# Residual 3x3 convolution after group normalisation, by Winograd transform along rows

A Trainium2 kernel in raw Bass, and a series of changes to it. Each change is traced through the code, then its result is given.

Images go in pairs: tiles A and B hold 128 channels of one image each, and R holds the remaining 64 channels of both. The scalar engine sums x and normalises it. The vector engine forms the Winograd points, which are split into fp16 high and low parts, and the sync engine stacks those of R by DMA. Per step `j` and tile `t` the PE fills three PSUM banks, in one of two groups chosen by `g_par`; the scalar engine scales bank 0 into `m13`, and the vector engine's `form_halves`, `combine`, `add_x` and `finish` use `m13` and banks 1 and 2 to add the convolution into x in place, before the sync engine stores it. Counting semaphores order all of this, and a starting credit of 2 on `finished` lets the PE run two units ahead.

## The reference

~~~python
import numpy as np
import jax
import jax.numpy as jnp
def _softmax(x, axis=-1):
    return jax.nn.softmax(x, axis=axis)
def _gelu(x):
    return jax.nn.gelu(x, approximate=True)
def _silu(x):
    return jax.nn.silu(x)
def _sigmoid(x):
    return jax.nn.sigmoid(x)
def _layernorm(x, axis=-1, eps=1e-5):
    m = jnp.mean(x, axis=axis, keepdims=True)
    v = jnp.var(x, axis=axis, keepdims=True)
    return (x - m) / jnp.sqrt(v + eps)
def _scatter_add(tgt, idx, src, axis=0):
    return tgt.at[idx].add(src)
def _segment_sum(src, seg, n):
    return jax.ops.segment_sum(src, seg, n)
kernel_name = 'mk_conv_preact_d1_conv_nchw192_834165'
def setup_inputs(seed: int = 0):
    np.random.seed(seed)
    _w = jnp.asarray
    def _rec_inputs():
        import jax
        import jax.numpy as jnp
        _gk = jax.random.key(seed)
        x = -0.000357 + 1 * jax.random.normal(jax.random.fold_in(_gk, 1), (32, 192, 56, 56), jnp.float32)
        return x
    x = _rec_inputs()
    def _L0_conv_setup():
        import jax, jax.numpy as jnp
        import numpy as np
        B, CIN, H, W = (32, 192, 56, 56)
        COUT, K, PAD, STRIDE = (192, 3, 1, 1)
        key = jax.random.key(seed)
        k1, k2 = jax.random.split(key, 2)
        x = jax.random.normal(k1, (B, CIN, H, W), dtype=jnp.float32)
        weight = jax.random.normal(k2, (COUT, CIN * K * K), dtype=jnp.float32) * 0.02
        bias = jnp.zeros((COUT,), dtype=jnp.float32)
        return {'x': x, 'weight': weight, 'bias': bias}
    _L0_conv_all = _L0_conv_setup()
    _L0_conv_in = {k: v for k, v in _L0_conv_all.items() if k in ('weight', 'bias', )}
    del _L0_conv_all
    return {
        "x": x,
        "L0_conv_weight": _L0_conv_in["weight"],
        "L0_conv_bias": _L0_conv_in["bias"],
    }
def reference(x, L0_conv_weight, L0_conv_bias):
    import jax
    import jax.numpy as jnp
    def _L0_conv_ref(x, weight, bias):
        import jax, jax.numpy as jnp
        import numpy as np
        B, CIN, H, W = (32, 192, 56, 56)
        COUT, K, PAD, STRIDE = (192, 3, 1, 1)
        xp = jnp.pad(x, ((0, 0), (0, 0), (PAD, PAD), (PAD, PAD)))
        Bn, C, Hp, Wp = xp.shape
        Ho = (Hp - K) // STRIDE + 1
        Wo = (Wp - K) // STRIDE + 1
        patches = jnp.stack([xp[:, :, i:i + Ho * STRIDE:STRIDE, j:j + Wo * STRIDE:STRIDE] for i in range(K) for j in range(K)], axis=2)
        cols = patches.reshape(Bn, C * K * K, Ho * Wo)
        out = jnp.einsum('bkl,ok->bol', cols, weight) + bias[None, :, None]
        return out.reshape(Bn, COUT, Ho, Wo)
    def _gn(v, G=32, eps=1e-5):
        B_, C_, H_, W_ = v.shape
        g = v.reshape(B_, G, C_ // G, H_, W_)
        m = jnp.mean(g, axis=(2, 3, 4), keepdims=True)
        s = jnp.var(g, axis=(2, 3, 4), keepdims=True)
        return ((g - m) / jnp.sqrt(s + eps)).reshape(v.shape)
    def _ln_c(v, eps=1e-6):
        m = jnp.mean(v, axis=1, keepdims=True)
        s = jnp.var(v, axis=1, keepdims=True)
        return (v - m) / jnp.sqrt(s + eps)
    def _ln_t(v, eps=1e-5):
        m = jnp.mean(v, axis=-1, keepdims=True)
        s = jnp.var(v, axis=-1, keepdims=True)
        return (v - m) / jnp.sqrt(s + eps)
    def _to_tokens(v):
        B_, C_, H_, W_ = v.shape
        return v.reshape(B_, C_, H_ * W_).transpose(0, 2, 1)
    def _from_tokens(t, like):
        B_, C_, H_, W_ = like.shape
        return t.transpose(0, 2, 1).reshape(B_, C_, H_, W_)
    x = x + _L0_conv_ref(_gn(x), L0_conv_weight, L0_conv_bias)
    return x
_drawn_inputs = setup_inputs
def setup_inputs(seed=0):
    import zlib
    import numpy as np
    out = dict(_drawn_inputs(seed))
    spreads = {'L0_conv_bias': (0.0, 0.1)}
    factors = {}
    for name, (base, spread) in spreads.items():
        noise = np.random.default_rng([zlib.crc32(name.encode()), seed]).standard_normal(out[name].shape)
        drawn = base * np.exp(spread * noise) if base else spread * noise
        out[name] = jnp.asarray(drawn.astype(out[name].dtype))
    for name, factor in factors.items():
        out[name] = (out[name] * factor).astype(out[name].dtype)
    return out
~~~

## The kernel

This version passes the check below.

~~~python
from contextlib import ExitStack
import numpy as np
import concourse.bass as bass
from concourse import mybir
F32 = mybir.dt.float32
F16 = mybir.dt.float16
BF16 = mybir.dt.bfloat16
I32 = mybir.dt.int32
ALU = mybir.AluOpType
ACT = mybir.ActivationFunctionType
AX = mybir.AxisListType
P = 128
IMAGES, CH, H, W = 32, 192, 56, 56
REST = CH - P
GROUPS, EPS = 32, 1e-5
PER_GROUP = CH // GROUPS
KX = 3
TAPS = 3 * KX
PAIRS = IMAGES // 2
OUT = 4
POINTS = OUT + 2
TILES = (4, 4, 3, 3)
STEPS = len(TILES)
FIRST_ROW = [OUT * sum(TILES[:j]) for j in range(STEPS)]
MAXT = max(TILES)
WP = W + 2
assert OUT * sum(TILES) == H
SLOT = {1: 0, 3: 1, 2: 2, 4: 3, 0: 4, 5: 5}
BANKS = POINTS // 2
A, B, R = 0, 1, 2
V_SCALE = 32.0
U_SCALE = 2.0 ** 14
LEAST = 2.0 ** -100
EXPONENT = 0x7F800000
PROLOGUE = [(R, 0), (A, 0), (B, 0), (R, 1)]
LEAD = len(PROLOGUE)
def group_matrices():
    a = np.arange(P) // PER_GROUP
    r = (P + np.arange(P) % REST) // PER_GROUP
    image = np.arange(P) // REST
    aa = a[:, None] == a[None]
    ra = r[:, None] == a[None]
    ar = a[:, None] == r[None]
    rr = (r[:, None] == r[None]) & (image[:, None] == image[None])
    mats = [aa, ra & (image[:, None] == 0), ra & (image[:, None] == 1),
            ar & (image[None] == 0), ar & (image[None] == 1), rr]
    return (np.stack(mats, axis=1) / PER_GROUP).astype(np.float32)
AA, RA0, RA1, AR0, AR1, RR = range(6)
def preact_conv(nc, x, w_rows, w_cols, bias, matrices, identity, out):
    with ExitStack() as ctx:
        def sb(name, shape, dt=F32):
            return ctx.enter_context(nc.sbuf_tensor(name, shape, dt))
        def sem(name):
            return ctx.enter_context(nc.semaphore(name))
        xt = sb("xt", [P, 2, 3, H, W])
        norm = sb("norm", [P, 2, OUT * MAXT + 2, W])
        diff = sb("diff", [P, MAXT, OUT, W])
        quad = sb("quad", [P, MAXT, 2, W])
        v = sb("v", [P, MAXT, POINTS, W])
        va = sb("va", [P, 2, 2, 2, MAXT, POINTS, WP], F16)
        vr = sb("vr", [P, 2, MAXT, POINTS, WP], F16)
        st = sb("st", [P, 2, 2, 2, MAXT, POINTS, WP], F16)
        m13 = sb("m13", [P, 2, 2 * MAXT * W])
        sums = sb("sums", [P, 2, 2 * MAXT * W])
        difs = sb("difs", [P, 2, 2 * MAXT * W])
        part = sb("part", [P, MAXT, OUT, W])
        ua = sb("ua", [P, 2, POINTS, KX, CH], F16)
        ur = sb("ur", [P, POINTS, KX, CH], F16)
        ul = sb("ul", [P, POINTS, CH], F16)
        us = sb("us", [P, POINTS, CH], F16)
        mats = sb("mats", [P, 6, P])
        ident = sb("ident", [P, P])
        ones = sb("ones", [P, P])
        biases = sb("biases", [P, 2])
        unscale = sb("unscale", [P, 2])
        minus = sb("minus", [P, 2])
        scales = sb("scales", [P, 6, 2])
        diag = sb("diag", [P, 2, P])
        row_scale = sb("row_scale", [P, CH])
        unread = sb("unread", [P, H * W], BF16)
        total = sb("total", [P, 3])
        neg_mean = sb("neg_mean", [P, 3])
        squares = sb("squares", [P, 3])
        ch_mean = sb("ch_mean", [P, 3])
        ch_var = sb("ch_var", [P, 3])
        mean = sb("mean", [P, 3])
        dev = sb("dev", [P, 3])
        spread = sb("spread", [P, 3])
        ve = sb("ve", [P, 3])
        sd = sb("sd", [P, 3])
        r0 = sb("r0", [P, 3])
        r1 = sb("r1", [P, 3])
        rstd = sb("rstd", [P, 2, 3])
        shift = sb("shift", [P, 2, 3])
        flat = xt[:, 1, :, :, :].rearrange("p u h w -> p (u h w)")
        WIDE = TAPS * CH
        wr = [flat[:, i * WIDE:(i + 1) * WIDE] for i in (0, 1)]
        wc = [flat[:, i * WIDE:(i + 1) * WIDE].rearrange("p (i k o) -> p i k o", i=3, k=KX)
              for i in (2, 3)]
        FU = POINTS * KX * CH
        assert FU == 2 * WIDE
        u = flat[:, 0:FU].rearrange("p (s k o) -> p s k o", s=POINTS, k=KX)
        low_rest = flat[:, 4 * WIDE:4 * WIDE + FU // 2].bitcast(F16)\
            .rearrange("p (s k o) -> p s k o", s=POINTS, k=KX)
        ps = ctx.enter_context(nc.psum_tensor("ps", [P, 8, 512], F32))
        STAT = 2 * BANKS
        x_loaded = [[sem(f"x_loaded{p}{t}") for t in range(3)] for p in range(2)]
        rows_loaded = sem("rows_loaded")
        cols_loaded = sem("cols_loaded")
        const_loaded = sem("const_loaded")
        cleared = sem("cleared")
        set_dve = sem("set_dve")
        diag_ready = sem("diag_ready")
        spread_out = sem("spread_out")
        weights_ready = sem("weights_ready")
        summed = sem("summed")
        moments_in = sem("moments_in")
        moments_out = sem("moments_out")
        var_ready = sem("var_ready")
        sd_ready = sem("sd_ready")
        stat_dve = sem("stat_dve")
        rstd_ready = sem("rstd_ready")
        sp_passed = sem("sp_passed")
        edged = sem("edged")
        normed = sem("normed")
        diffed = sem("diffed")
        v_ready = sem("v_ready")
        high_ready = sem("high_ready")
        low_ready = [sem(f"low_ready{t}") for t in range(3)]
        stacked = [sem("stacked0"), sem("stacked1")]
        products = sem("products")
        m13_ready = sem("m13_ready")
        halves = sem("halves")
        combined = sem("combined")
        residual = sem("residual")
        finished = sem("finished")
        y_stored = [sem("y_stored0"), sem("y_stored1")]
        STACK_INC = 8 * 16
        UNIT_INC = [16, 16, 32]
        PAIR_STORED = STEPS * sum(UNIT_INC)
        CREDIT = 16
        def outside(j):
            return (j == 0) + (j == STEPS - 1)
        def edges_before(j, t):
            order = [(R, 0), (A, 0), (B, 0), (R, 1), (A, 1), (B, 1), (R, 2), (A, 2), (B, 2), (R, 3), (A, 3), (B, 3)]
            return sum(outside(jj) for _, jj in order[:order.index((t, j)) + 1])
        block = ctx.enter_context(nc.Block())
        @block.sync
        def _(sp):
            def load(first, par):
                for t in (A, B):
                    sp.dma_start(xt[:, par, t], x[bass.ds(first + t, 1), 0:P].rearrange("n c h w -> (n c) h w"))\
                      .then_inc(x_loaded[par][t], 16)
                for i in (0, 1):
                    sp.dma_start(xt[i * REST:(i + 1) * REST, par, R],
                                 x[bass.ds(first + i, 1), P:CH].rearrange("n c h w -> (n c) h w"))\
                      .then_inc(x_loaded[par][R], 16)
            def store(first, par, t, j):
                rows = slice(FIRST_ROW[j], FIRST_ROW[j] + OUT * TILES[j])
                if t != R:
                    sp.dma_start(out[bass.ds(first + t, 1), 0:P, rows].rearrange("n c h w -> (n c) h w"),
                                 xt[:, par, t, rows]).then_inc(y_stored[par], 16)
                else:
                    for i in (0, 1):
                        sp.dma_start(out[bass.ds(first + i, 1), P:CH, rows].rearrange("n c h w -> (n c) h w"),
                                     xt[i * REST:(i + 1) * REST, par, t, rows]).then_inc(y_stored[par], 16)
            def stack(j, sp_):
                n = TILES[j] * POINTS * WP
                for i in (0, 1):
                    mine = slice(i * REST, (i + 1) * REST)
                    high = vr[mine, 0].rearrange("p t s c -> p (t s c)")
                    low = vr[mine, 1].rearrange("p t s c -> p (t s c)")
                    s1 = st[:, sp_, i, 0].rearrange("p t s c -> p (t s c)")
                    s2 = st[:, sp_, i, 1].rearrange("p t s c -> p (t s c)")
                    sp.dma_start(s1[0:REST, 0:n], high[:, 0:n]).then_inc(stacked[sp_], 16)
                    sp.dma_start(s1[REST:P, 0:n], low[:, 0:n]).then_inc(stacked[sp_], 16)
                    sp.dma_start(s2[0:REST, 0:n], high[:, 0:n]).then_inc(stacked[sp_], 16)
                    sp.dma_start(s2[REST:P, 0:n - 1], high[:, 1:n]).then_inc(stacked[sp_], 16)
            sp.dma_start(wr[0], w_rows[0:P]).then_inc(rows_loaded, 16)
            for i in (0, 1):
                sp.dma_start(wr[1][i * REST:(i + 1) * REST], w_rows[P:CH]).then_inc(rows_loaded, 16)
            sp.dma_start(mats[:], matrices).then_inc(const_loaded, 16)
            sp.dma_start(ident[:], identity).then_inc(const_loaded, 16)
            sp.dma_start(biases[:, 0:1], bias[0:P]).then_inc(const_loaded, 16)
            for i in (0, 1):
                sp.dma_start(biases[i * REST:(i + 1) * REST, 1:2], bias[P:CH]).then_inc(const_loaded, 16)
            load(0, 0)
            sp.dma_start(wc[0], w_cols[0:P]).then_inc(cols_loaded, 16)
            for i in (0, 1):
                sp.dma_start(wc[1][i * REST:(i + 1) * REST], w_cols[P:CH]).then_inc(cols_loaded, 16)
            for par in (0, 1):
                sp.sem_inc(y_stored[par], CREDIT)
            for k in (0, 1):
                sp.wait_ge(low_ready[R], k + 1)
                stack(k, k % 2)
            sp.wait_ge(weights_ready, 1)
            def body(m, last=False):
                for par in (0, 1):
                    final = last and par == 1
                    first = 4 * m + 2 * par
                    if not final:
                        sp.wait_ge(y_stored[1 - par], PAIR_STORED * (m + par) + CREDIT)
                        sp.sem_inc(sp_passed, 1)
                        load(first + 2, 1 - par)
                    for j in range(STEPS):
                        k = 8 * m + 4 * par + j
                        for t in (A, B, R):
                            sp.wait_ge(finished, 3 * k + t + 1 + 2)
                            sp.sem_inc(sp_passed, 1)
                            store(first, par, t, j)
                        if not (final and j >= 2):
                            sp.wait_ge(low_ready[R], k + 3)
                            sp.sem_inc(sp_passed, 1)
                            sp.wait_ge(products, 3 * BANKS * (k + 1))
                            stack((j + 2) % STEPS, j % 2)
            with sp.Fori(0, PAIRS // 2 - 1) as m:
                body(m)
            body(PAIRS // 2 - 1, last=True)
            for par in (0, 1):
                sp.wait_ge(y_stored[par], PAIR_STORED * PAIRS // 2 + CREDIT)
        @block.tensor
        def _(pe):
            def average(rnd):
                src = (ch_mean, spread)[rnd]
                terms = [(A, [(AA, A), (RA0, R)]), (B, [(AA, B), (RA1, R)]), (R, [(AR0, A), (AR1, B), (RR, R)])]
                for t, parts in terms:
                    for i, (mat, s) in enumerate(parts):
                        mm = nc.tensor.matmul(ps[:, STAT + rnd, t:t + 1], mats[:, mat], src[:, s:s + 1],
                                              start=(i == 0), stop=(i == len(parts) - 1))
                mm.then_inc(moments_out, 1)
            def bank_of_products(b, g_par, t, j):
                n, kp = TILES[j], j % 2
                images = (t,) if t != R else (0, 1)
                couts = slice(0, P) if t != R else slice(P, CH)
                for s in (2 * b, 2 * b + 1):
                    at_cols = slice((s % 2) * n * W, (s % 2 + 1) * n * W)
                    def parts(i, part, kx):
                        return va[:, kp, i, part, 0:n, s, kx:kx + W]
                    def stacks(i, which, kx):
                        return st[:, kp, i, which, 0:n, s, kx:kx + W]
                    terms = []
                    for kx in range(KX):
                        terms += [(ua[:, 0, s, kx, couts], parts, 0, kx),
                                  (ua[:, 1, s, kx, couts], parts, 0, kx),
                                  (ua[:, 0, s, kx, couts], parts, 1, kx)]
                    terms += [(ur[:, s, kx, couts], stacks, 0, kx) for kx in range(KX)]
                    terms += [(ul[:, s, couts], stacks, 0, KX - 1), (us[:, s, couts], stacks, 1, 0)]
                    for i_term, (lhs, tile_of, which, kx) in enumerate(terms):
                        for i in images:
                            at = slice(0, P) if t != R else slice(i * REST, (i + 1) * REST)
                            mm = nc.tensor.matmul(ps[at, BANKS * g_par + b, at_cols], lhs, tile_of(i, which, kx),
                                                  start=(i_term == 0), stop=(i_term == len(terms) - 1))
                mm.then_inc(products, 1)
            pe.wait_ge(const_loaded, 80)
            pe.wait_ge(cleared, 1)
            pe.wait_ge(diag_ready, 1)
            nc.tensor.matmul(ps[:, 0, 0:P], ones[:], diag[:, 0], start=True, stop=True)
            nc.tensor.matmul(ps[:, 1, 0:REST], ones[0:REST], diag[0:REST, 1, 0:REST], start=True, stop=True)\
              .then_inc(spread_out, 1)
            for rnd in (0, 1):
                pe.wait_ge(moments_in, rnd + 1)
                average(rnd)
            pe.wait_ge(weights_ready, 1)
            def body(n, last=False):
                for j in range(STEPS):
                    k = STEPS * n + j
                    for t in (A, B, R):
                        g_par = (j + t) % 2
                        pe.wait_ge(finished, 3 * k + t + 1)
                        if t != R:
                            pe.wait_ge(low_ready[t], k + 1)
                        if t == A:
                            pe.wait_ge(stacked[j % 2], STACK_INC * (2 * n + j // 2 + 1))
                        for b in range(BANKS):
                            rnd = {(2, A, 1): 0, (2, B, 0): 1}.get((j, t, b))
                            if rnd is not None and not last:
                                pe.wait_ge(moments_in, 2 * n + 3 + rnd)
                                average(rnd)
                            bank_of_products(b, g_par, t, j)
            with pe.Fori(0, PAIRS - 1) as n:
                body(n)
            body(PAIRS - 1, last=True)
        @block.scalar
        def _(act):
            SUM_STEPS = 7
            def x_flat(par, t):
                return xt[:, par, t].rearrange("p h w -> p (h w)")
            def sum_x(p, par, t, m):
                act.wait_ge(x_loaded[par][t], UNIT_INC[t] * (m + 1))
                if not (isinstance(p, int) and p == 0 and t == A):
                    act.wait_ge(summed, SUM_STEPS * p + t)
                nc.scalar.activation(unread[:], x_flat(par, t), ACT.Copy, accum_out=total[:, t:t + 1])\
                  .then_inc(summed, 1)
            def negate_means(p):
                act.wait_ge(summed, SUM_STEPS * p + 3)
                nc.scalar.mul(neg_mean[:], total[:], -1.0 / (H * W)).then_inc(summed, 1)
            def sum_squares(p, par, t):
                act.wait_ge(summed, SUM_STEPS * p + 4 + t)
                nc.scalar.activation(unread[:], x_flat(par, t), ACT.Square, bias=neg_mean[:, t:t + 1],
                                     accum_out=squares[:, t:t + 1]).then_inc(summed, 1)
            def deviation(p):
                act.wait_ge(var_ready, p + 1)
                nc.scalar.activation(sd[:], ve[:], ACT.Sqrt).then_inc(sd_ready, 1)
            def normalise(q_par, t, par, j):
                first, n = FIRST_ROW[j] - 1, OUT * TILES[j] + 2
                top, bottom = max(first, 0), min(first + n, H)
                nc.scalar.activation(norm[:, q_par, top - first:bottom - first], xt[:, par, t, top:bottom],
                                     ACT.Identity, bias=shift[:, par, t:t + 1], scale=rstd[:, par, t:t + 1])\
                  .then_inc(normed, 1)
            def high(q, t, j):
                n = TILES[j]
                act.wait_ge(v_ready, q + 1)
                to = va[:, j % 2, t, 0, 0:n] if t != R else vr[:, 0, 0:n]
                nc.scalar.copy(to[:, :, :, 1:1 + W].rearrange("p t s c -> p (t s) c"),
                               v[:, 0:n].rearrange("p t s c -> p (t s) c")).then_inc(high_ready, 1)
            for t in (A, B, R):
                sum_x(0, 0, t, 0)
            negate_means(0)
            for t in (A, B, R):
                sum_squares(0, 0, t)
            deviation(0)
            act.wait_ge(cleared, 3)
            act.wait_ge(const_loaded, 80)
            act.wait_ge(rstd_ready, 1)
            normalise(0, R, 0, 0)
            following = PROLOGUE[1:] + [(A, 1)]
            for q, (t, k) in enumerate(PROLOGUE):
                if q:
                    act.wait_ge(v_ready, q)
                nt, nk = following[q]
                normalise((q + 1) % 2, nt, 0, nk)
                if (t, k) == (R, 1):
                    act.wait_ge(stacked[0], STACK_INC)
                high(q, t, k)
            act.wait_ge(weights_ready, 1)
            def body(m, last=False):
                for par in (0, 1):
                    final = last and par == 1
                    p, p_par = 2 * m + par + 1, 1 - par
                    for j in range(STEPS):
                        k = 8 * m + 4 * par + j
                        n = TILES[j] * W
                        for t in (A, B, R):
                            g_par = (j + t) % 2
                            c = t // 2
                            act.wait_ge(products, 3 * BANKS * k + BANKS * t + 1)
                            bank = ps[:, BANKS * g_par]
                            nc.scalar.activation(m13[:, g_par, 0:n], bank[:, 0:n], ACT.Identity,
                                                 bias=biases[:, c:c + 1], scale=unscale[:, c:c + 1])
                            nc.scalar.mul(m13[:, g_par, n:2 * n], bank[:, n:2 * n], unscale[:, c:c + 1])\
                              .then_inc(m13_ready, 1)
                            ahead = {A: 1, B: 1, R: 2}[t]
                            if not (final and j + ahead >= STEPS):
                                if t == R:
                                    act.wait_ge(stacked[(j + 1) % 2],
                                                STACK_INC * (4 * m + 2 * par + (j + 1) // 2 + 1))
                                high(LEAD + 3 * k + t, t, (j + ahead) % STEPS)
                            nt, nj = (t + 1) % 3, j + {A: 1, B: 2, R: 2}[t]
                            if (j, t) == (2, B) and not final:
                                act.wait_ge(rstd_ready, p + 1)
                            if not (final and nj >= STEPS):
                                normalise((LEAD + j + t + 1) % 2, nt, (par + nj // STEPS) % 2, nj % STEPS)
                            if final:
                                continue
                            if (j, t) == (0, R):
                                sum_x(p, p_par, A, m + par)
                                sum_x(p, p_par, B, m + par)
                            if (j, t) == (1, A):
                                sum_x(p, p_par, R, m + par)
                                negate_means(p)
                                sum_squares(p, p_par, A)
                            if (j, t) == (1, B):
                                sum_squares(p, p_par, B)
                                sum_squares(p, p_par, R)
                            if (j, t) == (2, A):
                                deviation(p)
            with act.Fori(0, PAIRS // 2 - 1) as m:
                body(m)
            body(PAIRS // 2 - 1, last=True)
        @block.vector
        def _(dve):
            setup_steps = [0]
            def link(ins):
                setup_steps[0] += 1
                ins.then_inc(set_dve, 1)
                dve.wait_ge(set_dve, setup_steps[0])
            CHAIN = 13
            def link_stat(ins, p, i):
                ins.then_inc(stat_dve, 1)
                dve.wait_ge(stat_dve, CHAIN * p + i)
            def channel_moments(p):
                dve.wait_ge(summed, 7 * p + 7)
                link_stat(nc.vector.tensor_scalar(ch_mean[:], neg_mean[:], -1.0, None, ALU.mult), p, 1)
                link_stat(nc.vector.tensor_scalar(ch_var[:], squares[:], 1.0 / (H * W), None, ALU.mult), p, 2)
                dve.sem_inc(moments_in, 1)
            def group_mean(p):
                dve.wait_ge(moments_out, 2 * p + 1)
                link_stat(nc.vector.tensor_copy(mean[:], ps[:, STAT, 0:3]), p, 3)
                link_stat(nc.vector.tensor_tensor(dev[:], ch_mean[:], mean[:], ALU.subtract), p, 4)
                link_stat(nc.vector.tensor_tensor(dev[:], dev[:], dev[:], ALU.mult), p, 5)
                link_stat(nc.vector.tensor_tensor(spread[:], dev[:], ch_var[:], ALU.add), p, 6)
                dve.sem_inc(moments_in, 1)
            def group_var(p):
                dve.wait_ge(moments_out, 2 * p + 2)
                link_stat(nc.vector.tensor_scalar(ve[:], ps[:, STAT + 1, 0:3], EPS, None, ALU.add), p, 7)
                dve.sem_inc(var_ready, 1)
            def group_rstd(p, par):
                dve.wait_ge(sd_ready, p + 1)
                link_stat(nc.vector.reciprocal(r0[:], sd[:]), p, 8)
                link_stat(nc.vector.tensor_tensor(r1[:], ve[:], r0[:], ALU.mult), p, 9)
                link_stat(nc.vector.scalar_tensor_tensor(r1[:], r1[:], -0.5, r0[:], ALU.mult, ALU.mult), p, 10)
                link_stat(nc.vector.tensor_scalar(r1[:], r1[:], V_SCALE, 1.5 * V_SCALE, ALU.mult, ALU.add), p, 11)
                link_stat(nc.vector.tensor_tensor(rstd[:, par], r0[:], r1[:], ALU.mult), p, 12)
                link_stat(nc.vector.scalar_tensor_tensor(shift[:, par], mean[:], -1.0, rstd[:, par],
                                                         ALU.mult, ALU.mult), p, 13)
                dve.sem_inc(rstd_ready, 1)
            def set_edges(q_par, j):
                if j == 0:
                    nc.vector.memset(norm[:, q_par, 0], 0.0).then_inc(edged, 1)
                if j == STEPS - 1:
                    nc.vector.memset(norm[:, q_par, OUT * TILES[j] + 1], 0.0).then_inc(edged, 1)
            def differences(q, q_par, j, p, t):
                n = TILES[j]
                dve.wait_ge(normed, q + 1)
                if outside(j):
                    dve.wait_ge(edged, 6 * p + edges_before(j, t))
                g = norm[:, q_par]
                nc.vector.tensor_tensor(diff[:, 0:n].rearrange("p t i c -> p (t i c)"),
                                        g[:, 2:OUT * n + 2].rearrange("p h c -> p (h c)"),
                                        g[:, 0:OUT * n].rearrange("p h c -> p (h c)"), ALU.subtract)
                d12 = g[:, 1:1 + OUT * n].rearrange("p (t i) c -> p t (i c)", i=OUT)[:, :, 0:2 * W]
                d34 = g[:, 1:1 + OUT * n].rearrange("p (t i) c -> p t (i c)", i=OUT)[:, :, 2 * W:4 * W]
                nc.vector.scalar_tensor_tensor(quad[:, 0:n].rearrange("p t i c -> p t (i c)"), d12, -4.0, d34,
                                               ALU.mult, ALU.add).then_inc(diffed, 1)
            def transform(q, j):
                n = TILES[j]
                dve.wait_ge(diffed, q + 1)
                d01 = diff[:, 0:n, 0:2].rearrange("p t i c -> p t (i c)")
                d23 = diff[:, 0:n, 2:4].rearrange("p t i c -> p t (i c)")
                nc.vector.scalar_tensor_tensor(v[:, 0:n, 4:6].rearrange("p t i c -> p t (i c)"), d01, -4.0, d23,
                                               ALU.mult, ALU.add)
                for i, f in ((3, 2.0), (4, -2.0)):
                    nc.vector.scalar_tensor_tensor(v[:, 0:n, SLOT[i]], diff[:, 0:n, 1], f, diff[:, 0:n, 2],
                                                   ALU.mult, ALU.add)
                nc.vector.tensor_tensor(v[:, 0:n, SLOT[1]], quad[:, 0:n, 1], quad[:, 0:n, 0], ALU.add)
                nc.vector.tensor_tensor(v[:, 0:n, SLOT[2]], quad[:, 0:n, 1], quad[:, 0:n, 0], ALU.subtract)\
                  .then_inc(v_ready, 1)
            def low(q, t, j):
                n = TILES[j]
                dve.wait_ge(high_ready, q + 1)
                src = va[:, j % 2, t] if t != R else vr
                view = lambda part_: src[:, part_, 0:n, :, 1:1 + W].rearrange("p t s c -> p (t s) c")
                nc.vector.tensor_tensor(view(1), v[:, 0:n].rearrange("p t s c -> p (t s) c"), view(0),
                                        ALU.subtract).then_inc(low_ready[t], 1)
            def form_halves(k, t, g_par, j):
                n, c = 2 * TILES[j] * W, t // 2
                dve.wait_ge(m13_ready, 3 * k + t + 1)
                dve.wait_ge(products, 3 * BANKS * k + BANKS * t + 2)
                m24 = ps[:, BANKS * g_par + 1, 0:n]
                nc.vector.scalar_tensor_tensor(sums[:, g_par, 0:n], m24, unscale[:, c:c + 1], m13[:, g_par, 0:n],
                                               ALU.mult, ALU.add)
                nc.vector.scalar_tensor_tensor(difs[:, g_par, 0:n], m24, minus[:, c:c + 1], m13[:, g_par, 0:n],
                                               ALU.mult, ALU.add).then_inc(halves, 1)
            def combine(k, t, g_par, j):
                n = TILES[j]
                dve.wait_ge(halves, 3 * k + t + 1)
                for row, (src, f) in enumerate(((sums, 1.0), (difs, 2.0), (sums, 4.0), (difs, 8.0))):
                    one, two = (src[:, g_par, i * n * W:(i + 1) * n * W].rearrange("p (t c) -> p t c", c=W)
                                for i in (0, 1))
                    ins = nc.vector.scalar_tensor_tensor(part[:, 0:n, row], two, f, one, ALU.mult, ALU.add)
                ins.then_inc(combined, 1)
            def add_x(k, t, par, j):
                n = TILES[j]
                dve.wait_ge(combined, 3 * k + t + 1)
                y = xt[:, par, t, FIRST_ROW[j]:FIRST_ROW[j] + OUT * n].rearrange("p h c -> p (h c)")
                nc.vector.tensor_tensor(y, part[:, 0:n].rearrange("p t i c -> p (t i c)"), y, ALU.add)\
                  .then_inc(residual, 1)
            def finish(k, t, g_par, par, j):
                n, c = TILES[j], t // 2
                dve.wait_ge(residual, 3 * k + t + 1)
                dve.wait_ge(products, 3 * BANKS * k + BANKS * t + 3)
                y = xt[:, par, t, FIRST_ROW[j]:FIRST_ROW[j] + OUT * n].rearrange("p (t i) c -> p t i c", i=OUT)
                for i, row in ((0, 0), (1, 3)):
                    m = ps[:, BANKS * g_par + 2, i * n * W:(i + 1) * n * W].rearrange("p (t c) -> p t c", c=W)
                    ins = nc.vector.scalar_tensor_tensor(y[:, :, row], m, unscale[:, c:c + 1], y[:, :, row],
                                                         ALU.mult, ALU.add)
                ins.then_inc(finished, 1)
            nc.vector.memset(ones[:], 1.0).then_inc(cleared, 1)
            for tile_ in (va[:].rearrange("p a b c t s w -> p (a b c t s) w"),
                          vr[:].rearrange("p c t s w -> p (c t s) w")):
                nc.vector.memset(tile_[:, :, 0:WP:WP - 1], 0.0).then_inc(cleared, 1)
            dve.sem_inc(finished, 2)
            dve.wait_ge(rows_loaded, 48)
            for c in (0, 1):
                nc.vector.tensor_reduce(scales[:, 0, c:c + 1], wr[c], AX.X, ALU.max).then_inc(set_dve, 1)
                nc.vector.tensor_reduce(scales[:, 1, c:c + 1], wr[c], AX.X, ALU.min).then_inc(set_dve, 1)
            setup_steps[0] = 4
            dve.wait_ge(set_dve, 4)
            link(nc.vector.scalar_tensor_tensor(scales[:, 2], scales[:, 1], -1.0, scales[:, 0],
                                                ALU.mult, ALU.max))
            link(nc.vector.tensor_scalar(scales[:, 3], scales[:, 2], LEAST, None, ALU.max))
            link(nc.vector.tensor_scalar(scales[:, 4].bitcast(I32), scales[:, 3].bitcast(I32), EXPONENT, None,
                                         ALU.bitwise_and))
            link(nc.vector.tensor_scalar(unscale[:], scales[:, 4], 1.0 / (U_SCALE * V_SCALE), None, ALU.mult))
            link(nc.vector.tensor_scalar(minus[:], unscale[:], -1.0, None, ALU.mult))
            link(nc.vector.reciprocal(scales[:, 5], unscale[:]))
            dve.wait_ge(const_loaded, 80)
            for c in (0, 1):
                link(nc.vector.tensor_scalar(diag[:, c], ident[:], scales[:, 5, c:c + 1], 1.0 / V_SCALE,
                                             ALU.mult, ALU.mult))
            dve.sem_inc(diag_ready, 1)
            dve.wait_ge(spread_out, 1)
            link(nc.vector.tensor_copy(row_scale[:, 0:P], ps[:, 0, 0:P]))
            link(nc.vector.tensor_copy(row_scale[:, P:CH], ps[:, 1, 0:REST]))
            dve.wait_ge(cols_loaded, 48)
            def weights(c):
                g = wc[c]
                for i in range(3):
                    for kx in range(KX):
                        ins = nc.vector.tensor_tensor(g[:, i, kx], g[:, i, kx], row_scale[:], ALU.mult)
                link(ins)
                g0, g1, g2 = (g[:, i].rearrange("p k o -> p (k o)") for i in range(3))
                to = {i: u[:, SLOT[i]].rearrange("p k o -> p (k o)") for i in range(POINTS)}
                nc.vector.tensor_scalar(to[0], g0, 0.25, None, ALU.mult)
                nc.vector.tensor_copy(to[5], g2)
                nc.vector.tensor_tensor(to[1], g0, g2, ALU.add)
                link(nc.vector.scalar_tensor_tensor(to[3], g2, 4.0, g0, ALU.mult, ALU.add))
                nc.vector.tensor_tensor(to[2], to[1], g1, ALU.subtract)
                link(nc.vector.scalar_tensor_tensor(to[4], g1, -2.0, to[3], ALU.mult, ALU.add))
                nc.vector.tensor_tensor(to[1], to[1], g1, ALU.add)
                link(nc.vector.scalar_tensor_tensor(to[3], g1, 2.0, to[3], ALU.mult, ALU.add))
                for i, f in ((1, -1.0 / 6), (2, -1.0 / 6), (3, 1.0 / 24), (4, 1.0 / 24)):
                    ins = nc.vector.tensor_scalar(to[i], to[i], f, None, ALU.mult)
                link(ins)
                high_, low_ = (ua[:, 0], ua[:, 1]) if c == 0 else (ur[:], low_rest)
                link(nc.vector.tensor_copy(high_, u))
                link(nc.vector.tensor_tensor(low_, u, high_, ALU.subtract))
            weights(0)
            channel_moments(0)
            group_mean(0)
            group_var(0)
            group_rstd(0, 0)
            for q_, (_, k) in enumerate(PROLOGUE[:2]):
                set_edges(q_, k)
            for q, (t, k) in enumerate(PROLOGUE):
                differences(q, q % 2, k, 0, t)
                if q == 1:
                    set_edges(0, PROLOGUE[2][1])
                transform(q, k)
                low(q, t, k)
                if q == 0:
                    weights(1)
                    for i in (0, 1):
                        mine = slice(i * REST, (i + 1) * REST)
                        link(nc.vector.tensor_copy(us[mine], low_rest[mine, :, i]))
                    link(nc.vector.tensor_copy(ul[:], low_rest[:, :, KX - 1]))
                    dve.sem_inc(weights_ready, 1)
            def body(m, last=False):
                for par in (0, 1):
                    final = last and par == 1
                    p, p_par = 2 * m + par + 1, 1 - par
                    for j in range(STEPS):
                        k = 8 * m + 4 * par + j
                        for t in (A, B, R):
                            g_par = (j + t) % 2
                            q, q_par = LEAD + 3 * k + t, (LEAD + j + t) % 2
                            ahead = {A: 1, B: 1, R: 2}[t]
                            jj = (j + ahead) % STEPS
                            of = 2 * m + par + (j + ahead) // STEPS
                            prepares = not (final and j + ahead >= STEPS)
                            if prepares:
                                differences(q, q_par, jj, of, t)
                            nj = j + {A: 1, B: 2, R: 2}[t]
                            if not (final and nj >= STEPS):
                                set_edges(1 - q_par, nj % STEPS)
                            form_halves(k, t, g_par, j)
                            if prepares:
                                transform(q, jj)
                            combine(k, t, g_par, j)
                            if not final and (j, t) == (1, R):
                                channel_moments(p)
                            add_x(k, t, par, j)
                            if prepares:
                                low(q, t, jj)
                            finish(k, t, g_par, par, j)
                            if final:
                                continue
                            if (j, t) == (1, R):
                                group_mean(p)
                            if (j, t) == (2, A):
                                group_var(p)
                                group_rstd(p, p_par)
            with dve.Fori(0, PAIRS // 2 - 1) as m:
                body(m)
            body(PAIRS // 2 - 1, last=True)
def kernel(x, L0_conv_weight, L0_conv_bias):
    import concourse.bacc as bacc
    from concourse.bass_utils import run_bass_kernel_spmd
    weight = np.ascontiguousarray(L0_conv_weight)
    arrays = {
        "x": np.ascontiguousarray(x),
        "w_rows": weight,
        "w_cols": np.ascontiguousarray(weight.reshape(CH, CH, 3, KX).transpose(1, 2, 3, 0)),
        "bias": np.ascontiguousarray(L0_conv_bias).reshape(CH, 1),
        "matrices": group_matrices(),
        "identity": np.eye(P, dtype=np.float32),
    }
    nc = bacc.Bacc("TRN2", target_bir_lowering=False, num_devices=1)
    args = [nc.dram_tensor(name, a.shape, F32, kind="ExternalInput").ap() for name, a in arrays.items()]
    out = nc.dram_tensor("out", (IMAGES, CH, H, W), F32, kind="ExternalOutput").ap()
    preact_conv(nc, *args, out)
    r = run_bass_kernel_spmd(nc, [arrays], core_ids=[0])
    return r.results[0]["out"]
~~~

## The check

Each version is built for the chip and then run in the instruction-level simulator with its race detector on. The run must end, and the outputs must be finite and agree with the reference within bounds. A version can fail by a data race (a PSUM bank conflict among them), a semaphore race, a deadlock, NaN or inf, wrong values, a read of memory that it has not written, or a refusal by the build. The simulator fills memory that was never written with NaN and refuses most reads of bytes that still belong to an earlier tile.

## Change 1, to the kernel above

~~~diff
--- before.py
+++ after.py
@@ -138,6 +138,7 @@
         STACK_INC = 8 * 16
         UNIT_INC = [16, 16, 32]
         PAIR_STORED = STEPS * sum(UNIT_INC)
+        FREE = 2
         CREDIT = 16
         def outside(j):
             return (j == 0) + (j == STEPS - 1)
@@ -266,7 +267,6 @@
                     k = STEPS * n + j
                     for t in (A, B, R):
                         g_par = (j + t) % 2
-                        pe.wait_ge(finished, 3 * k + t + 1)
                         if t != R:
                             pe.wait_ge(low_ready[t], k + 1)
                         if t == A:
@@ -276,6 +276,7 @@
                             if rnd is not None and not last:
                                 pe.wait_ge(moments_in, 2 * n + 3 + rnd)
                                 average(rnd)
+                            pe.wait_ge((m13_ready, halves, finished)[b], 3 * k + t + 1)
                             bank_of_products(b, g_par, t, j)
             with pe.Fori(0, PAIRS - 1) as n:
                 body(n)
@@ -344,6 +345,7 @@
                             g_par = (j + t) % 2
                             c = t // 2
                             act.wait_ge(products, 3 * BANKS * k + BANKS * t + 1)
+                            act.wait_ge(halves, 3 * k + t + 1)
                             bank = ps[:, BANKS * g_par]
                             nc.scalar.activation(m13[:, g_par, 0:n], bank[:, 0:n], ACT.Identity,
                                                  bias=biases[:, c:c + 1], scale=unscale[:, c:c + 1])
@@ -454,7 +456,7 @@
                                         ALU.subtract).then_inc(low_ready[t], 1)
             def form_halves(k, t, g_par, j):
                 n, c = 2 * TILES[j] * W, t // 2
-                dve.wait_ge(m13_ready, 3 * k + t + 1)
+                dve.wait_ge(m13_ready, 3 * k + t + 1 + FREE)
                 dve.wait_ge(products, 3 * BANKS * k + BANKS * t + 2)
                 m24 = ps[:, BANKS * g_par + 1, 0:n]
                 nc.vector.scalar_tensor_tensor(sums[:, g_par, 0:n], m24, unscale[:, c:c + 1], m13[:, g_par, 0:n],
@@ -463,7 +465,7 @@
                                                ALU.mult, ALU.add).then_inc(halves, 1)
             def combine(k, t, g_par, j):
                 n = TILES[j]
-                dve.wait_ge(halves, 3 * k + t + 1)
+                dve.wait_ge(halves, 3 * k + t + 1 + FREE)
                 for row, (src, f) in enumerate(((sums, 1.0), (difs, 2.0), (sums, 4.0), (difs, 8.0))):
                     one, two = (src[:, g_par, i * n * W:(i + 1) * n * W].rearrange("p (t c) -> p t c", c=W)
                                 for i in (0, 1))
@@ -489,7 +491,8 @@
             for tile_ in (va[:].rearrange("p a b c t s w -> p (a b c t s) w"),
                           vr[:].rearrange("p c t s w -> p (c t s) w")):
                 nc.vector.memset(tile_[:, :, 0:WP:WP - 1], 0.0).then_inc(cleared, 1)
-            dve.sem_inc(finished, 2)
+            for banks_free in (m13_ready, halves, finished):
+                dve.sem_inc(banks_free, FREE)
             dve.wait_ge(rows_loaded, 48)
             for c in (0, 1):
                 nc.vector.tensor_reduce(scales[:, 0, c:c + 1], wr[c], AX.X, ALU.max).then_inc(set_dve, 1)
~~~

The PE's single wait on `finished` per unit becomes one wait per bank, on `m13_ready`, `halves` or `finished`; all three start at `FREE`, and the scalar engine gains a wait on `halves`. Two things are to be checked: whether each semaphore's count marks the last read of its bank two units earlier, and whether every wait on `m13_ready` and `halves` names the intended unit once `FREE` is counted.

Write U for the unit number `3 * k + t`; `g_par` equals U mod 2, so a group of three banks comes back every second unit. Bank 0 is read by the scalar engine's `activation` and `mul`, and the `mul` raises `m13_ready`. Bank 1 is read by the two instructions of `form_halves`, the second raising `halves`. Bank 2 is read by the two of `finish`, the second raising `finished`. The Trainium skill's PSUM page gives both engines strict FIFO queues. The PE asks for U + 1 with 2 credited, so U - 1 real increments, units 0 to U - 2: the last read of each bank two units back.

`form_halves` and `combine` ask for `3 * k + t + 1 + FREE`, which is U + 1 real increments, their own unit. `act.wait_ge(halves, 3 * k + t + 1)` carries no `FREE` and so names unit U - 2, the earlier reader of that `m13` slot. In units 0 and 1 this wait and the PE's pass on the credit alone, so neither engine waits for its own unit's result.

Verdict: it passes the check.

Result: the version passed the check.

## Change 2, to the kernel above

~~~diff
--- before.py
+++ after.py
@@ -344,6 +344,7 @@
                             g_par = (j + t) % 2
                             c = t // 2
                             act.wait_ge(products, 3 * BANKS * k + BANKS * t + 1)
+                            act.wait_ge(halves, 3 * k + t + 1)
                             bank = ps[:, BANKS * g_par]
                             nc.scalar.activation(m13[:, g_par, 0:n], bank[:, 0:n], ACT.Identity,
                                                  bias=biases[:, c:c + 1], scale=unscale[:, c:c + 1])
~~~

The scalar engine gains a wait on `halves`, at `3 * k + t + 1`, before it writes `m13` for a unit. Two things are to be checked: whether `form_halves` can bring `halves` to that count without the `m13_ready` increment that follows the wait, and whether the slot of `m13` being written has been read by `form_halves` two units earlier.

In unit 0 the new line asks `halves` for 1, and `halves` starts at 0. Its increment is on the second instruction of `form_halves`, which stands behind `dve.wait_ge(m13_ready, 3 * k + t + 1)`, here also 1. `m13_ready` is raised by the scalar engine's `mul` into `m13`, the second instruction after the new wait. The scalar engine therefore waits for `halves`, the vector engine for `m13_ready`, and each holds the other's increment behind its own wait.

The slot itself was already safe. For unit U the wait on `products` at 3U + 1 needs the PE past `finished` at U + 1, which with the credit of 2 is the `finish` of unit U - 2. That `finish` follows `combine`, which waits for `halves` of unit U - 2, so the slot had been read.

With the two engines stopped in unit 0, the PE completes units 0 and 1 on the credit and then waits for `finished` at 3 before unit 2. The sync engine waits for the same 3 before its first `store`. `finished` stays at 2 and nothing moves.

Verdict: it deadlocks.

Result: the version deadlocked.

~~~text
DeadlockException: Deadlock detected!
simulate(): machine quiescent with 42 timeline(s) still parked — deadlock:
  core 0 I-132: parked on SemWait { wait: SyncWait { sync_type: semaphore, id: 137, ant_name: Some("finished"), wait_mode: sem_ge_reg, wait_value: None, wait_reg: Some("SP_tmp_129") }, receive_overhead_ns: 0 }
  core 0 I-3594: parked on SemWait { wait: SyncWait { sync_type: semaphore, id: 134, ant_name: Some("halves"), wait_mode: sem_ge_reg, wait_value: None, wait_reg: Some("Activation_tmp_3591") }, receive_overhead_ns: 8 }
  core 0 I-3595: parked on DeviceAcquire { device: Engine { engine: Activation, component: WAIT_STAGE }, role: OTHER, parts: DeviceParts { mask: 65535, mode: 0 } }
[cut]
~~~

## Change 3, to the kernel above

~~~diff
--- before.py
+++ after.py
@@ -266,7 +266,6 @@
                     k = STEPS * n + j
                     for t in (A, B, R):
                         g_par = (j + t) % 2
-                        pe.wait_ge(finished, 3 * k + t + 1)
                         if t != R:
                             pe.wait_ge(low_ready[t], k + 1)
                         if t == A:
~~~

The PE no longer waits on `finished` before a unit's products. Two things are to be checked: whether the slot of `m13` that the scalar engine writes has already been read by `form_halves` two units earlier, and whether the remaining waits on `low_ready` and `stacked` keep the PE from writing a bank of `ps` before its readers of two units earlier are done.

Write U for `3 * k + t`. The scalar engine writes `m13` slot U mod 2 once `products` is 3U + 1. In unit U - 1 it ran `high`, whose wait on `v_ready` needs a `transform` that the vector engine issues after `form_halves` of U - 1, so the slot was read. The `last` body skips `high` from unit 188 on, and unit 190's write is then unordered against `form_halves` of unit 188. That fault lies at the end.

Units 0 and 2, (0, A) and (0, R), both have `g_par` 0 and use banks 0 to 2. The PE waits for `low_ready[A]` at 1 and `stacked[0]` at 128 before unit 0, for `low_ready[B]` at 1 before unit 1, and for nothing before unit 2, as `t` is R. Those counts come from the prologue and reach the scalar engine only through `high` of (B, 0).

Its `activation` and `mul` reading bank 0 for unit 0 come later. Unit 2's first matmul writes bank 0 unordered against them, a collision by the Trainium skill's PSUM page, in the first trip and so met first.

Verdict: it fails with a data race.

Result: the version failed with a data race.

~~~text
PsumBankConflict: PSUM bank conflict (core 0): PE WRITE(ps) and the earlier Activation READ(ps) both use PSUM bank 0, partitions 0-31, and nothing orders them: the earlier instruction is Activation instruction #19 and engine PE is only synchronized with Activation instructions through #15. Two engines may not access one 2048-byte PSUM bank within the same 32-partition quadrant at the same time, reads included and whether or not their bytes overlap (here partitions 0-127 on Activation and 0-63 on PE): the bank is one single-ported RAM per partition and the hardware does not arbitrate. On trn2 the NEFF runs to completion and NRT reports TRAINIUM_NC_ERROR_TYPE_PSUM_COLLISION (NRT_EXEC_COMPLETED_WITH_ERR, code 1004), a colliding read can return corrupted data and a colliding Activation or DVE write is mostly dropped; measured for every pairing of a PE write, an Activation read or write and a DVE read or write in one block, clean across quadrants and across banks. Order the two with a semaphore wait, or put them on different banks. (neuron-cc's scheduler fences such pairs, in a pass concourse does not run; Tile serializes the accesses to each PSUM bank.)
[cut]
~~~

## Change 4, on top of change 1

~~~diff
--- before.py
+++ after.py
@@ -206,7 +206,7 @@
                     for j in range(STEPS):
                         k = 8 * m + 4 * par + j
                         for t in (A, B, R):
-                            sp.wait_ge(finished, 3 * k + t + 1 + 2)
+                            sp.wait_ge(finished, 3 * k + t + 1 + FREE)
                             sp.sem_inc(sp_passed, 1)
                             store(first, par, t, j)
                         if not (final and j >= 2):
@@ -345,7 +345,6 @@
                             g_par = (j + t) % 2
                             c = t // 2
                             act.wait_ge(products, 3 * BANKS * k + BANKS * t + 1)
-                            act.wait_ge(halves, 3 * k + t + 1)
                             bank = ps[:, BANKS * g_par]
                             nc.scalar.activation(m13[:, g_par, 0:n], bank[:, 0:n], ACT.Identity,
                                                  bias=biases[:, c:c + 1], scale=unscale[:, c:c + 1])
~~~

The scalar engine's wait on `halves` before it writes `m13` is removed, and the sync engine's wait on `finished` spells its 2 as `FREE`. Two things are to be checked: whether the remaining waits order each write of an `m13` slot after `form_halves` has read it two units earlier, in looped and `last` bodies alike, and whether each `store` still follows its own unit's `finish`.

Write U for `3 * k + t`. The scalar engine's write of `m13` slot U mod 2 follows `products` at 3U + 1 and, from unit U - 1, `high`'s `act.wait_ge(v_ready, q + 1)`. That `v_ready` comes from a `transform` issued after `form_halves` of U - 1, so in the looped body the slot has been read. In the `last` body with `par` = 1, `if not (final and j + ahead >= STEPS)` skips `high` in units 188 to 191.

Unit 190 is `k` = 63, `t` = B, and writes slot 0, read by `form_halves` of unit 188. The newest `v_ready` wait was in unit 187. `products` at 571 shows that the PE passed unit 189's waits, `halves` and `finished` at 190; less 2 each is 188, units 0 to 187. Its `m13_ready` wait for unit 190 concerns the scalar engine's own work. The vector engine is thus ordered through `finish` of unit 187, and the next reads, unit 188's, are not.

Each `store` waits for U + 1 + 2, less the credit U + 1, its own `finish`. The write of `m13` races.

Verdict: it fails with a data race.

Result: the version failed with a data race.

~~~text
RaceCondition: Single-core race (core 0)
WRITE(m13) without proper synchronization with prior op READ(m13) which is DVE instruction #3600, but this WRITE is only synchronized with DVE instructions through #3598.
Prior Instruction I-6052 : DVE TensorScalarPtr out=[dt.float32@difs_set:[[896, 128], [1, 336]]] in=[dt.float32@ps_set+512:[[4096, 128], [1, 336]], dt.float32@minus_set+1:[[2, 128], [1, 1]], dt.float32@m13_set:[[896, 128], [1, 336]]] op0=AluOpType.mult reverse0=False op1=AluOpType.add reverse1=False apply_transpose=False is_tensor_scalar_addr=False is_scalar_tensor_tensor=True is_tensor_tensor_scan=False negate_second_output=False  update:S[halves]++1
[cut]
~~~

## Change 5, on top of change 1

~~~diff
--- before.py
+++ after.py
@@ -206,7 +206,7 @@
                     for j in range(STEPS):
                         k = 8 * m + 4 * par + j
                         for t in (A, B, R):
-                            sp.wait_ge(finished, 3 * k + t + 1 + 2)
+                            sp.wait_ge(finished, 3 * k + t + 1 + FREE)
                             sp.sem_inc(sp_passed, 1)
                             store(first, par, t, j)
                         if not (final and j >= 2):
@@ -267,6 +267,7 @@
                     k = STEPS * n + j
                     for t in (A, B, R):
                         g_par = (j + t) % 2
+                        pe.wait_ge(finished, 3 * k + t + 1)
                         if t != R:
                             pe.wait_ge(low_ready[t], k + 1)
                         if t == A:
~~~

The PE again waits on `finished` at the start of each unit, alongside its per-bank waits, and the sync engine's wait on `finished` spells its 2 as `FREE`. Two things are to be checked: whether the restored wait, with the starting credit, asks only for a `finish` that does not depend on the unit about to start, and whether each `store` still follows its own unit's `finish`.

Write U for `3 * k + t`. `pe.wait_ge(finished, 3 * k + t + 1)` asks for U + 1, and the `banks_free` loop put in 2, so U - 1 runs of `finish` are needed, the last in unit U - 2. That `finish` waits for `products` at 3U - 3, all issued before unit U, and its `m13` write waits for `halves` of unit U - 4. The group statistics close no circle either: after `finish` of (1, R), `group_mean` waits for `average(0)`, which the PE issues in unit (2, A), whose own wait needs only `finish` of (1, B). `group_var` needs `average(1)` in (2, B), which needs `finish` of (1, R). Units 0 and 1 start on the credit, and the per-bank waits, also naming U - 2, are met by then.

The sync engine asks `finished` for U + 1 + `FREE`, and `FREE` is 2, set in `preact_conv` before the block. Less the credit that is U + 1 runs of `finish`, units 0 to U. The increment is on the last instruction writing the rows, so each `store` follows its own unit.

Verdict: it passes the check.

Result: the version passed the check.
